# A change to a kernel

A Trainium2 kernel in raw Bass. Each change is traced through the code before it is run; then its result is given, and at the end why.

## The inputs

From the reference program:

~~~python
kernel_name = 'mk_conv_seq_d2_conv_nchw384_r2_53edb6'
~~~

The reference program's inputs, by name, type and shape:

~~~text
x: float32 [16, 192, 56, 56]
L0_conv_Wqkv: float32 [576, 192]
L0_conv_bqkv: float32 [576]
L0_conv_Wout: float32 [192, 192]
L0_conv_bout: float32 [192]
L0_conv_bias_table: float32 [169, 12]
L0_conv_rel_idx: int32 [49, 49]
L1_conv_dw_w: float32 [192, 1, 7, 7]
L1_conv_dw_b: float32 [192]
L1_conv_ln_g: float32 [192]
L1_conv_ln_b: float32 [192]
L1_conv_w1: float32 [192, 768]
L1_conv_b1: float32 [768]
L1_conv_grn_g: float32 [768]
L1_conv_grn_b: float32 [768]
L1_conv_w2: float32 [768, 192]
L1_conv_b2: float32 [192]
~~~

## The kernel

This version passes the check below. Parts that the changes do not touch are left out, as marked.

~~~python
from contextlib import ExitStack
import concourse.bass as bass
from concourse import mybir
F32, BF16, F16 = mybir.dt.float32, mybir.dt.bfloat16, mybir.dt.float16
I8, I32 = mybir.dt.int8, mybir.dt.int32
ALU = mybir.AluOpType
ACT = mybir.ActivationFunctionType
AX = mybir.AxisListType
RMAX = bass.bass_isa.ReduceOp.max
P = 128
IMG, C, HW = 16, 192, 56
TOK = HW * HW
CK = C // 2
NPART = 3
WS, NWIN = 7, HW // 7
N = WS * WS
HEADS, HD = 12, 16
# ... lines 18 to 23 left out
UP = UB * PAIRS
HM = HEADS * N
G, HG = 3, 4
# ... lines 27 to 32 left out
PITCH = 64
# ... lines 34 to 49 left out
def chain(eng, sem, start=0):
    count = [start]
    def link(ins):
        count[0] += 1
        ins.then_inc(sem, 1)
        eng.wait_ge(sem, count[0])
    link.count = count
# ... lines 57 to 62 left out
def setup(nc, a, ctx):
    s = Names()
    s.nc, s.a, s.ctx = nc, a, ctx
    s.sb = lambda n, sh, dt: ctx.enter_context(nc.sbuf_tensor(n, sh, dt))
    s.sem = lambda n: ctx.enter_context(nc.semaphore(n))
    s.dram = lambda n, sh, dt: nc.dram_tensor(n, sh, dt, kind=a.kind(n)).ap()
    s.sc = s.sb("scalars", [P, 24], F32)
    s.idf = s.sb("ident_f32", [P, P], F32)
    s.idb = s.sb("ident_bf16", [P, P], BF16)
    s.idh = s.sb("ident_f16", [P, P], F16)
    s.onesf = s.sb("ones_f32", [P, P], F32)
    s.wT = [s.sb("wqkvT0", [CK + NPART, FPAD], BF16), s.sb("wqkvT1", [CK, FPAD], BF16)]
    s.woT = [s.sb("woutT0", [CK + NPART, C], BF16), s.sb("woutT1", [CK, C], BF16)]
    s.sw = s.sb("scale_wqkv", [P, NCH], F32)
    s.swo = s.sb("scale_wout", [CK, 2], F32)
    s.syc = s.sb("scale_y", [CK, 2], F32)
    s.qk8 = s.sb("qk_quant_scale", [P, G], F32)
    s.bpart = s.sb("bias_products", [P, HM], F32)
    s.xq = s.dram("xq", [IMG, CK, 2, TOK], BF16)
    s.qd = s.dram("qd", [UNITS, C, 2, UP * N], BF16)
    s.kd = s.dram("kd", [UNITS, C, 2, PITCH * UP], BF16)
    s.vd = s.dram("vd", [UNITS, 2, N, UP, HEADS * (HD + 1)], F16)
    s.od = s.dram("od", [UNITS, 2, N, UP, 2, CK], F32)
    s.yd = s.dram("yd", [NCB, P, IMG, 2, CB, QP], F16)
    s.zd = s.dram("zd", [IMG, P, NCB, ROWP, CB], F32)
# ... lines 88 to 93 stand in the diff
def split_bias(link, v, parts, b, r):
    link(v.tensor_copy(parts(0), b))
    link(v.tensor_tensor(r, b, parts(0), ALU.subtract))
    link(v.tensor_copy(parts(1), r))
    link(v.tensor_tensor(r, r, parts(1), ALU.subtract))
    link(v.tensor_copy(parts(2), r))
def phase_input(s):
    nc = s.nc
    CHN, PART = 6, IMG * C * TOK // P
    W = PART // (2 * CHN)
    xv = s.a.x.rearrange("b c h w -> (b c h w)").rearrange("(p n) -> p n", p=P)
    with ExitStack() as c:
        sb = lambda n, sh, dt: c.enter_context(nc.sbuf_tensor(n, sh, dt))
        xb = [sb(f"x_chunk{k}", [P, W], F32) for k in range(2)]
        part = sb("x_max_part", [P, 2 * CHN], F32)
        wl = sb("w_rows", [P, NCH, C], F32)
        w8 = sb("w_int8", [P, NCH, C], I8)
        wx = sb("w_ext", [P, NCH, C + NPART], BF16)
        bq = sb("b_rows", [P, NCH], F32)
        br = sb("b_rest", [P, NCH], F32)
        wi = sb("w_inv", [P, NCH], F32)
        iw = sb("iw", [P, NCH], F32)
        pt = [c.enter_context(nc.psum_tensor(f"wT_psum{k}", [P, FPAD], BF16)) for k in range(2)]
# ... lines 117 to 119 left out
        blk = c.enter_context(nc.Block())
# ... lines 121 to 192 left out
def phase_qkv_range(s):
    nc = s.nc
    STEPS = NWIN * NCH
    with ExitStack() as c:
        sb = lambda n, sh, dt: c.enter_context(nc.sbuf_tensor(n, sh, dt))
# ... lines 198 to 205 left out
        ps = c.enter_context(nc.psum_tensor("qkv_psum", [P, 8, 512], F32))
        ld = [s.sem(f"xi_loaded{k}") for k in range(2)]
        st = [s.sem(f"xi_stored{k}") for k in range(2)]
        round8, quant, ones = s.sem("x_rounded"), s.sem("x_quantized"), s.sem("ones_rows")
# ... lines 210 to 212 left out
        blk = c.enter_context(nc.Block())
        pairs = s.xq.rearrange("(i k) p t n -> i k p t n", k=2)
        @blk.sync
        def _(sp):
            def load(i, first):
                for k in range(2):
                    image = bass.ds(2 * i + k, 1)
                    if not first:
                        sp.wait_ge(quant, 2 * i + k - 1)
                    sp.dma_start(xb[k][:], s.a.x[image].rearrange("b (t p) h w -> p (b t) (h w)", t=2)).then_inc(ld[k], 16)
                    if not first or k:
                        sp.wait_ge(quant, 2 * i + k)
                        before = pairs[bass.ds(i, 1), 0] if k else pairs[bass.ds(i - 1, 1), 1]
                        sp.dma_start(before.rearrange("b p t n -> (b p) t n"), xi[1 - k][0:CK]).then_inc(st[1 - k], 16)
            peeled(sp, IMG // 2, load)
            sp.wait_ge(quant, IMG)
            sp.dma_start(s.xq[IMG - 1], xi[1][0:CK]).then_inc(st[1], 16)
            for k in range(2):
                sp.wait_ge(st[k], 16 * IMG // 2)
        @blk.gpsimd
# ... lines 233 to 238 stand in the diff
        def _(act):
            def image(i, first):
                for k in range(2):
                    act.wait_ge(ld[k], 16 * i + 16)
                    if not (first and k == 0):
                        act.wait_ge(quant, 2 * i + k)
                    nc.scalar.activation(x8[:], xb[k][:], ACT.Copy, scale=col(s, INVX, CK)).then_inc(round8, 1)
                    act.wait_ge(round8, 2 * i + k + 1)
                    if not first:
                        act.wait_ge(st[k], 16 * i)
                        act.wait_ge(mm, NG * (2 * i + k - 1))
                    for t in range(2):
                        for wx in range(NWIN):
                            src = x8[:, t, :].rearrange("p (y w x) -> p y w x", w=NWIN, x=WS)[:, :, wx, :]
                            dst = xi[k][0:CK, t, :].rearrange("p (b o a n) -> p b o a n", b=NWIN, o=2, a=PAIRS)[:, :, wx % 2, wx // 2, :]
                            last = nc.scalar.copy(dst.rearrange("p b (y x) -> p b y x", x=WS), src.rearrange("p (b y) x -> p b y x", b=NWIN))
                    last.then_inc(quant, 1)
            peeled(act, IMG // 2, image)
        @blk.tensor
        def _(pe):
            pe.wait_ge(ones, 2)
# ... lines 260 to 274 left out
        def _(dve):
# ... lines 276 to 307 left out
            link(v.tensor_scalar(s.qk8[:], s.sw[:, 0:G], am3[:, 1:2], None, ALU.mult))
# ... lines 309 to 311 left out
def phase_qkv(s):
    nc = s.nc
    H1 = HD + 1
    with ExitStack() as c:
        sb = lambda n, sh, dt: c.enter_context(nc.sbuf_tensor(n, sh, dt))
# ... lines 317 to 320 left out
        sk = [sb(f"k_out{k}", [P, 2, 2, PITCH, UP], BF16) for k in range(2)]
# ... lines 322 to 324 left out
        pq = c.enter_context(nc.psum_tensor("qk_psum", [P, 4, 512], F32))
        pv = c.enter_context(nc.psum_tensor("v_psum", [P, 2, 2, 512], F32))
        ld = [s.sem(f"xu_loaded{k}") for k in range(2)]
        st = [s.sem(f"qkv_stored{k}") for k in range(2)]
        ones, vr, ch = s.sem("xu_ones"), s.sem("v_row_psum"), s.sem("p1b_chain")
        qmm, qev, qcv = s.sem("qk_product"), s.sem("qk_rounded"), s.sem("qk_placed")
        vmm, vev, vcv = s.sem("v_product"), s.sem("v_rounded"), s.sem("v_placed")
        blk = c.enter_context(nc.Block())
# ... lines 333 to 343 left out
        def _(pool):
            link = chain(pool, ones)
# ... lines 346 to 368 left out
        def _(pe):
            pe.wait_ge(ones, 6)
# ... lines 371 to 418 left out
        def _(dve):
# ... lines 420 to 426 left out
            dve.wait_ge(ones, 6)
# ... lines 428 to 442 left out
                                          q4[r0:r1, j, :].rearrange("p (o n) -> p o n", o=2)).then_inc(qcv, 1)
                        for j, r0, r1 in ((1, 64, P), (2, 0, P)):
                            v.tensor_copy(sk[k][r0:r1, j - 1, :, 0:N, 4 * b:4 * b + 4].rearrange("p o n a -> p o a n"),
                                          q4[r0:r1, j, :].rearrange("p (o a n) -> p o a n", o=2, a=PAIRS)).then_inc(qcv, 1)
            peeled(dve, IMG, unit)
def load_qk(s, eng, u, q, kt, sem):
    for o in range(2):
        src = s.kd[u].rearrange("u (g r) o n -> r (u g) o n", g=G)[:, :, o, :]
        eng.dma_start(kt[64 * o:64 * o + 64, :, o, :], src).then_inc(sem, 16)
        for h in range(HG):
            src = s.qd[u].rearrange("u (g h r) o n -> r (u g) h o n", g=G, h=HG)[:, :, h, o, :]
            p0 = 64 * o + HD * h
            eng.dma_start(q[p0:p0 + HD, :, h, :], src).then_inc(sem, 16)
NLOAD = 10
def qk_product(nc, out, q, kt, j):
    for g in range(G):
        last = nc.tensor.matmul(out[:, g, 0:HG * N], kt[:, g].rearrange("p o n -> p (o n)")[:, j::UP],
                                q[:, g, :, j * N:(j + 1) * N], start=True, stop=True)
    return last
def phase_range(s):
# ... lines 463 to 470 stand in the diff
        relf = sb("rel_f32", [P, N, N], F32)
        ioi = sb("iota_i", [P, 2], I32)
        iof = sb("iota_f", [P, 2], F32)
        tab = sb("bias_table_rows", [P, 2, HEADS], F32)
        bias = sb("bias", [P, HEADS, N], F32)
        b8 = sb("bias_int", [P, HEADS, N], I8)
        e8 = sb("ext_int", [P, HM], I8)
        bs = sb("bias_scale", [P, 2, HEADS], F32)
        ps = c.enter_context(nc.psum_tensor("range_psum", [P, 4, 4, 256], F32))
        ld = [s.sem(f"r_loaded{k}") for k in range(2)]
        zero, prod, emax, emin = s.sem("r_zeroed"), s.sem("pairs_multiplied"), s.sem("r_max"), s.sem("r_min")
        ch, small, iot, ohr, bp = s.sem("r_chain"), s.sem("rel_loaded"), s.sem("iota_done"), s.sem("onehot_ready"), s.sem("bias_psum")
        ar = s.sem("r_allreduce")
        NT = s.a.table.shape[0]
        blk = c.enter_context(nc.Block())
        @blk.sync
        def _(sp):
            sp.dma_start(rel[:], s.a.rel.unsqueeze(0).broadcast_to([P, N, N])).then_inc(small, 16)
# ... lines 489 to 495 stand in the diff
                    if not first:
                        sp.wait_ge(prod, UP * (2 * i + k - 1))
                    load_qk(s, sp, u, q[k], kt[k], ld[k])
# ... lines 499 to 506 stand in the diff
            nc.gpsimd.partition_all_reduce(bs[:, 1, :], bs[:, 0, :], P, RMAX).then_inc(ar, 1)
            pool.wait_ge(ch, 18)
            nc.gpsimd.partition_all_reduce(col(s, T1), col(s, T0), P, RMAX).then_inc(ar, 1)
            pool.wait_ge(ch, 33)
            nc.gpsimd.partition_all_reduce(col(s, T1), col(s, T0), P, RMAX).then_inc(ar, 1)
        @blk.tensor
        def _(pe):
            pe.wait_ge(ohr, 1)
            flat = ps[:].rearrange("p a b c -> p (a b c)")
            for m in range(N):
                o = m * HEADS if m < 42 else 512 + (m - 42) * HEADS
                for t in range(2):
                    for w in range(2):
                        last = nc.tensor.matmul(flat[64 * w:64 * w + 64, o:o + HEADS], oh[:, t, m, :], tab[:, t, :],
                                                start=t == 0, stop=t == 1, skip_group_check=True)
            last.then_inc(bp, 1)
            pe.wait_ge(ch, 6)
            def unit(i, first):
                for k in range(2):
                    pe.wait_ge(ld[k], 16 * NLOAD * (i + 1))
                    for j in range(UP):
                        if not (first and k == 0 and j < 4):
                            pe.wait_ge(emin, 32 * i + 16 * k + j - 3)
                        qk_product(nc, ps[:, j % 4], q[k], kt[k], j).then_inc(prod, 1)
            peeled(pe, IMG, unit)
        @blk.vector
        def _(dve):
# ... lines 534 to 552 left out
            dve.wait_ge(ar, 1)
# ... lines 554 to 559 left out
            def unit(i, first):
                for k in range(2):
                    for j in range(UP):
                        n = 16 * k + j
                        dve.wait_ge(prod, 32 * i + n + 1)
                        for e, op, done in ((ext[0], ALU.max, emax), (ext[1], ALU.min, emin)):
                            if not (first and n == 0):
                                dve.wait_ge(done, 32 * i + n)
                            v.tensor_tensor(e[:], ps[:, j % 4, 0:G, 0:HG * N], e[:], op).then_inc(done, 1)
# ... lines 569 to 575 left out
            dve.wait_ge(ar, 2)
# ... lines 577 to 587 left out
                link(v.tensor_tensor(ef, ef, bf, ALU.add))
            link(v.tensor_reduce(col(s, T0), ext[0][:], AX.XY, ALU.max, apply_absolute_value=True))
            link(v.tensor_reduce(col(s, T2), ext[1][:], AX.XY, ALU.max, apply_absolute_value=True))
            link(v.tensor_tensor(col(s, T0), col(s, T0), col(s, T2), ALU.max))
            dve.wait_ge(ar, 3)
            link(v.tensor_scalar(col(s, T1), col(s, T1), AMIN, None, ALU.max))
            link(v.tensor_scalar(col(s, S2), col(s, T1), 1.0 / QMAX, None, ALU.mult))
            link(v.reciprocal(col(s, T2), col(s, T1)))
            link(v.tensor_scalar(col(s, INV2), col(s, T2), QMAX, None, ALU.mult))
            link(v.tensor_tensor(col(s, RAT), col(s, SA), col(s, INV2), ALU.mult))
            link(v.memset(s.bpart[:], 0.0))
            for p0 in (0, 64):
                link(v.tensor_scalar(s.bpart[p0:p0 + N, :], bf[p0:p0 + N, :], s.sc[p0:p0 + N, INV2:INV2 + 1], OFF, ALU.mult, ALU.add))
PV0 = 4 * (HD + 1)
LAG_A2, LAG_MX, LAG_L, LAG_E, LAG_PV, LAG_N = 1, 2, 3, 4, 6, 7
def value_slot(j):
    return j % 2 * (UP // 2) + j // 2
def phase_attention(s):
    nc = s.nc
    H1 = HD + 1
    CHUNKS = [(0, 0), (128, 0), (256, 0), (384, 0), (HM - P, 512 - (HM - P))]
# ... lines 609 to 616 stand in the diff
        a2 = [sb(f"logit_int{k}", [P, HM], F16) for k in range(4)]
        nmx = [sb(f"neg_max{k}", [P, 5, 2], F16) for k in range(4)]
        e = [sb(f"exp{k}", [P, HM], F32) for k in range(2)]
        eh = [sb(f"exp_hi{k}", [P, 6, 2, 64], F16) for k in range(4)]
        el = [sb(f"exp_lo{k}", [P, 6, 2, 64], F16) for k in range(4)]
        rec = sb("sum_recip", [P, 24], F32)
        ost = sb("o_stat", [P, 1], F32)
        orun = sb("o_run", [P, 1], F32)
        pp = pb("p_psum", [P, 4, 256], F32)
        pt = pb("t_psum", [P, 8, P], F16)
        pl = pb("l_psum", [P, 2, 1024], F32)
        po = pb("o_psum", [P, 512], F32)
# ... lines 629 to 634 stand in the diff
        recd, ostd, ch, ar = s.sem("recip_done"), s.sem("o_stat_done"), s.sem("p4_chain"), s.sem("o_allmax")
        blk = c.enter_context(nc.Block())
        TAIL = UNITS * UP
        def steps(eng, step):
            def turn(i, first):
                for k in range(2):
                    for j in range(UP):
                        step(32 * i + 16 * k + j, 16 * k + j, lambda lag: not first or 16 * k + j >= lag)
            peeled(eng, IMG, turn)
            for j in range(LAG_N):
# ... lines 645 to 651 stand in the diff
                    sp.dma_start(s.od[bass.ds(u, 1)].rearrange("u h n j w f -> (u h) n j w f")[h], o[k][64 * h:64 * h + N]).then_inc(st[k], 16)
            def unit(i, first):
                for k in range(2):
                    u = bass.ds(2 * i + k, 1)
                    if not first:
                        sp.wait_ge(qk, UP * (2 * i + k - 1))
# ... lines 658 to 663 stand in the diff
                        store(2 * i + k - 2, k)
            peeled(sp, IMG, unit)
            for k in range(2):
                store(UNITS - 2 + k, k)
            for k in range(2):
                sp.wait_ge(st[k], 32 * IMG)
# ... lines 670 to 677 stand in the diff
                if stage(LAG_E):
                    r, m = (l - LAG_E) % 4, n - LAG_E
                    pool.wait_ge(hid, m + 1)
                    if stage(LAG_E + 4):
                        pool.wait_ge(pvd, m - 3)
                    src = e[r % 2][:].rearrange("p (a b n) -> p b a n", a=2, b=6)
                    for a in range(2):
                        last = nc.gpsimd.tensor_tensor(el[r][:, :, a, 0:N], src[:, :, a], eh[r][:, :, a, 0:N], ALU.subtract)
                    last.then_inc(lod, 1)
            steps(pool, step)
            pool.wait_ge(ch, 1)
# ... lines 689 to 695 stand in the diff
                        pe.wait_ge(a1d, n)
                    k, j = l // UP % 2, l % UP
                    if j == 0:
                        pe.wait_ge(ld[k], loaded(n, l))
                    qk_product(nc, pp, q[k], kt[k], j).then_inc(qk, 1)
                if stage(LAG_L):
                    m, r, bank = n - LAG_L, (l - LAG_L) % 4, (l - LAG_L) % 2
                    pe.wait_ge(mxd, m + 1)
                    if stage(LAG_L + 2):
                        pe.wait_ge(hid, m - 1)
                    nc.tensor.matmul(pl[:, bank, 0:512], s.idh[:], a2[r][:, 0:512], start=True, stop=False)
                    nc.tensor.matmul(pl[:, bank, 512:HM], s.idh[:], a2[r][:, 512:HM], start=True, stop=False)
                    for ci, (c0, skip) in enumerate(CHUNKS):
                        for w in range(2):
                            last = nc.tensor.matmul(pl[64 * w:64 * w + 64, bank, c0 + skip:c0 + P], nmx[r][:, ci, w:w + 1].broadcast_to([P, 64]),
                                                    s.idh[:, skip:P], start=False, stop=ci in (3, 4))
                    last.then_inc(lgd, 1)
                if stage(LAG_PV):
                    m, lm = n - LAG_PV, (l - LAG_PV) % (2 * UP)
                    k, j, r = lm // UP, lm % UP, lm % 4
# ... lines 716 to 720 left out
                    for b in range(6):
                        rhs = vt[k][:, :, value_slot(j), :].rearrange("p w (a b c) -> p a w b c", a=2, b=6)[:, :, :, b, :]
                        for x in (eh, el):
                            last = nc.tensor.matmul(po[:, b * PV0:(b + 1) * PV0], x[r][:, b].rearrange("p a n -> p (a n)"), rhs,
                                                    start=x is eh, stop=x is el)
# ... lines 726 to 734 left out
            def loaded(n, l, lag=0):
                m = n - lag - (l - lag) % (2 * UP)
                return 16 * NLOAD + m * (16 * NLOAD // 32)
            steps(pe, step)
        @blk.scalar
        def _(act):
            def step(n, l, stage):
                if stage(LAG_E):
                    m, r, bank = n - LAG_E, (l - LAG_E) % 4, (l - LAG_E) % 2
                    act.wait_ge(lgd, m + 1)
                    if stage(LAG_E + 2):
                        act.wait_ge(lod, m - 1)
                    if stage(LAG_E + 4):
                        act.wait_ge(pvd, m - 3)
                    nc.scalar.activation(e[r % 2][:], pl[:, bank, 0:HM], ACT.Exp, scale=col(s, S2))
                    nc.scalar.activation(eh[r][:].rearrange("p b a n -> p a b n")[:, :, :, 0:N],
                                         pl[:, bank, 0:HM].rearrange("p (a b n) -> p a b n", a=2, b=6), ACT.Exp, scale=col(s, S2)).then_inc(hid, 1)
                if stage(0):
                    act.wait_ge(qk, n + 1)
                    if stage(2):
# ... lines 755 to 767 stand in the diff
                    k, j = lm // UP, lm % UP
                    dve.wait_ge(pvd, m + 1)
                    if stage(LAG_N + 1):
                        dve.wait_ge(nrm, 2 * m)
                    if j == 0 and stage(LAG_N + 2 * UP):
                        dve.wait_ge(st[k], m - lm)
                    v.reciprocal(rec[:], po[:, 0:24 * H1].rearrange("p (x c) -> p x c", c=H1)[:, :, HD]).then_inc(recd, 1)
                if stage(LAG_MX):
                    m, r = n - LAG_MX, (l - LAG_MX) % 4
                    dve.wait_ge(td, m + 1)
                    if stage(LAG_MX + 4):
                        dve.wait_ge(lgd, m - 3)
                    v.tensor_reduce(nmx[r][:], pt[:, 0:5].rearrange("p c (w n) -> p c w n", w=2)[:, :, :, 0:N], AX.X, ALU.max,
                                    negate=True).then_inc(mxd, 1)
                if stage(LAG_N):
                    m, lm = n - LAG_N, (l - LAG_N) % (2 * UP)
                    k, j = lm // UP, lm % UP
                    dve.wait_ge(recd, m + 2)
                    for a in range(2):
                        rows = slice(64 * a, 64 * a + N)
                        src = po[rows, 0:6 * PV0].rearrange("p (b a w c) -> p b a w c", b=6, a=2, w=2)[:, :, a, :, 0:HD]
# ... lines 789 to 817 left out
            dve.wait_ge(ar, 1)
# ... lines 819 to 826 left out
def phase_project(s):
    nc = s.nc
    ROWS = HW + 2
    with ExitStack() as c:
        sb = lambda n, sh, dt: c.enter_context(nc.sbuf_tensor(n, sh, dt))
        pb = lambda n, sh, dt: c.enter_context(nc.psum_tensor(n, sh, dt))
        oi = [sb(f"o_in{k}", [P, UP, 2, CK], F32) for k in range(2)]
        oq = [sb(f"o_int{k}", [P, UP, 2, CK], F16) for k in range(2)]
        ot = [[sb(f"oT{t}_{k}", [CK + NPART * (t == 0), ROWS, PITCH], BF16) for t in range(2)] for k in range(2)]
        y = [sb(f"y_out{k}", [P, NCB, 2, CB, QP], F16) for k in range(2)]
        r = [sb(f"r_out{k}", [CK, 2, TOK], F32) for k in range(2)]
        wo, wo8, wx = sb("wo_rows", [CK, 2, C], F32), sb("wo_int8", [CK, 2, C], I8), sb("wo_ext", [CK, 2, C + NPART], BF16)
        bo, br, inv, am = (sb(n, [CK, 2], F32) for n in ("bo", "bo_rest", "wo_inv", "wo_amax"))
        c2, b2 = sb("res_const", [CK, 2], F32), sb("b2_rows", [CK, 2], F32)
        w2, gb = sb("w2_rows", [P, NF, C], F32), sb("grnb_rows", [P, NF], F32)
        dw, line = sb("dw_rows", [CK, 2, KW * KW], F32), sb("dw_line", [CK, 2, LINE], F32)
        lines = [sb(f"dw_line_{n}", [CK, 2, LINE], F16) for n in ("hi", "lo")]
        mp, ma = sb("y_part_max", [P, 2], F32), sb("y_all_max", [P, 2], F32)
        tick = sb("tick", [1, 3], F32)
        ysc, lsc = sb("y_scale", [P, 1], F32), sb("line_scale", [P, 1], F32)
        pt = pb("oT_psum", [P, 2, NWIN, P], F16)
        py = pb("y_psum", [P, 2, 512], F32)
        pr = pb("r_psum", [P, 2, 512], F32)
        pw = pb("wo_psum", [P, 2, 2, P], BF16)
        pc = pb("c2_psum", [P, 2], F32)
        wl, ones, wx_ready, wtp, wtd = s.sem("wo_loaded"), s.sem("p5_preset"), s.sem("wo_ext_ready"), s.sem("woT_psum"), s.sem("woT_done")
        ch, c2p, lst = s.sem("p5_chain"), s.sem("c2_psum_done"), s.sem("line_stored")
        ld = [s.sem(f"o_loaded{k}") for k in range(2)]
        sty = [s.sem(f"y_stored{k}") for k in range(2)]
# ... lines 856 to 862 stand in the diff
        NY = (QP + 1) // 2
        def images(eng, image):
            image(0, True, lambda k: True)
            with eng.Fori(1, IMG // 2 - 1) as i:
                image(i, False, lambda k: True)
            image(IMG // 2 - 1, False, lambda k: k == 0)
        blk = c.enter_context(nc.Block())
        @blk.sync
        def _(sp):
            for d, src in ((wo, s.a.wout.rearrange("(t p) c -> p t c", t=2)), (bo, s.a.bout.rearrange("(t p) -> p t", t=2)),
                           (b2, s.a.b2.rearrange("(t p) -> p t", t=2)), (w2, s.a.w2.rearrange("(f p) c -> p f c", f=NF)),
# ... lines 874 to 880 stand in the diff
                        u = 4 * i + 2 * k + hf
                        if not (first and k == 0):
                            sp.wait_ge(oqd, u - 1)
                        for h in range(2):
                            sp.dma_start(oi[hf][64 * h:64 * h + N], s.od[bass.ds(u, 1)].rearrange("u h n j w f -> (u h) n j w f")[h]).then_inc(ld[hf], 16)
            peeled(sp, IMG // 2, image)
        @blk.gpsimd
        def _(pool):
            link = chain(pool, ones)
# ... lines 890 to 898 stand in the diff
            nc.gpsimd.partition_all_reduce(ma[:], mp[:], P, RMAX).then_inc(ar, 1)
            pool.wait_ge(ch, LCH)
            for x in range(2):
                for t in range(2):
                    nc.gpsimd.dma_start(s.gd[x, t * CK:(t + 1) * CK, :], lines[x][:, t, :]).then_inc(lst, 16)
            def quantize(u, hf, first):
                pool.wait_ge(ld[hf], 16 * (u - hf) + 32)
                if not first:
                    pool.wait_ge(tr, UB * (u - 1))
                nc.gpsimd.tensor_tensor(tick[:, hf + 1:hf + 2], tick[:, 0:1], tick[:, 0:1], ALU.add)
                nc.gpsimd.tensor_scalar(oq[hf][:].rearrange("p j w f -> p (j w f)"), oi[hf][:].rearrange("p j w f -> p (j w f)"),
                                        col(s, INVO), OFF, ALU.mult, ALU.add).then_inc(oqd, 1)
            def image(i, first, has_next):
                for k in range(2):
                    m = 2 * i + k
                    if has_next(1):
                        for hf in range(2):
                            quantize(2 * m + 4 + hf, hf, False)
                    pool.wait_ge(ye, NY * (m + 1))
                    pool.wait_ge(re, 2 * NTC * (m + 1))
                    pool.dma_start(s.yd[:, :, bass.ds(m, 1)].rearrange("b p i x c q -> p (b i) (x c q)"),
                                   y[k][:].rearrange("p b x c q -> p b (x c q)")).then_inc(sty[k], 16)
                    pool.dma_start(s.rd[bass.ds(m, 1)].rearrange("i (t p) n -> (i p) t n", t=2), r[k][:]).then_inc(strr[k], 16)
            for u in range(4):
                quantize(u, u % 2, u < 2)
            images(pool, image)
            for k in range(2):
                pool.wait_ge(sty[k], 16 * IMG // 2)
                pool.wait_ge(strr[k], 16 * IMG // 2)
            pool.wait_ge(lst, 64)
        @blk.tensor
        def _(pe):
            pe.wait_ge(wx_ready, 1)
            for t in range(2):
                nc.tensor.transpose(pw[0:CK + NPART, 0, t, 0:CK], wx[:, t, 0:CK + NPART], s.idb[0:CK, 0:CK])
                last = nc.tensor.transpose(pw[0:CK, 1, t, 0:CK], wx[:, t, CK + NPART:], s.idb[0:CK, 0:CK])
            last.then_inc(wtp, 1)
            pe.wait_ge(wl, 16 * 6)
            for t in range(2):
                for f in range(NF):
# ... lines 939 to 945 stand in the diff
                    pe.wait_ge(oqd, 2 * m + hf + 1)
                if not early:
                    pe.wait_ge(otd, 2 * (NWIN * m + b - 1))
                for w in range(NWIN):
                    last = nc.tensor.transpose(pt[0:CK, b % 2, w, :], oq[hf][:, 4 * bb + w // 2, w % 2, :], s.idh[:])
                last.then_inc(tr, 1)
            for b in range(NWIN):
                band(0, b, b < 2)
            def image(i, first, has_next):
                for k in range(2):
                    m = 2 * i + k
                    pe.wait_ge(otd, 16 * (m + 1))
                    for x in range(NY):
                        if not (first and k == 0 and x < 2):
                            pe.wait_ge(ye, NY * m + x - 1)
                        for qq in range(2 * x, min(2 * x + 2, QP)):
                            for t in range(2):
                                rows = ot[k][t][:, ROWS - 2 * qq - 2:ROWS - 2 * qq, :].rearrange("p r x -> p (r x)")
                                last = nc.tensor.matmul(py[:, (x + k * NY) % 2, qq % 2 * C:(qq % 2 + 1) * C], rows, s.woT[t][:],
                                                        start=t == 0, stop=t == 1)
                        last.then_inc(ym, 1)
                        if x < 2 * NTC:
# ... lines 968 to 970 left out
                            for t in range(2):
                                last = nc.tensor.matmul(pr[0:CK, x % 2, 0:TCH], s.woT[t][:, mt * CK:(mt + 1) * CK],
                                                        backwards(ot[k][t], 8 * rr + 1, [[PITCH, 8], [1, HW]], CK + NPART * (t == 0)), start=t == 0, stop=t == 1)
# ... lines 974 to 980 left out
            def image(i, first):
                for k in range(2):
                    m = 2 * i + k
                    for x in range(NY):
                        act.wait_ge(ym, NY * m + x + 1)
                        if not first and x == 0:
                            act.wait_ge(sty[k], 16 * i)
                        nq = min(2, QP - 2 * x)
                        nc.scalar.activation(y[k][:, :, 0, :, 2 * x:2 * x + nq].rearrange("p b c q -> p q b c"),
                                             py[:, (x + k * NY) % 2, 0:nq * C].rearrange("p (q b c) -> p q b c", b=NCB, c=CB),
                                             ACT.Copy, scale=ysc[:]).then_inc(yh, 1)
                        if x == 2 * NTC:
                            break
                        act.wait_ge(rm, 2 * NTC * m + x + 1)
                        if not first and x == 0:
                            act.wait_ge(strr[k], 16 * i)
                        mt = x % 2
                        nc.scalar.activation(r[k][:, mt, x // 2 * TCH:(x // 2 + 1) * TCH], pr[0:CK, x % 2, 0:TCH], ACT.Identity,
                                             scale=s.syc[:, mt:mt + 1], bias=c2[:, mt:mt + 1]).then_inc(re, 1)
            peeled(act, IMG // 2, image)
# ... lines 1001 to 1006 stand in the diff
            link(v.tensor_scalar(am[:], am[:], AMIN, None, ALU.max))
            link(v.tensor_scalar(s.swo[:], am[:], 1.0 / QMAX, None, ALU.mult))
            link(v.reciprocal(inv[:], am[:]))
            link(v.tensor_scalar(inv[:], inv[:], QMAX, None, ALU.mult))
            for t in range(2):
                link(v.tensor_scalar(wo8[:, t, :], wo[:, t, :], inv[:, t:t + 1], None, ALU.mult))
            link(v.tensor_copy(wx[:, :, 0:CK], wo8[:, :, 0:CK]))
            link(v.tensor_copy(wx[:, :, CK + NPART:], wo8[:, :, CK:C]))
            link(v.tensor_scalar(s.syc[:], s.swo[:], col(s, SO, CK), None, ALU.mult))
            link(v.reciprocal(inv[:], s.syc[:]))
            link(v.tensor_tensor(bo[:], bo[:], inv[:], ALU.mult))
            link(v.memset(mp[:], 0.0))
            link(v.tensor_reduce(mp[0:CK, 0:1], bo[:], AX.X, ALU.max, apply_absolute_value=True))
            split_bias(link, v, lambda k: wx[:, :, CK + k], bo[:], br[:])
            v.tensor_scalar(am[:], am[:], 1.0, None, ALU.mult).then_inc(wx_ready, 1)
            dve.wait_ge(wtp, 1)
            link(v.tensor_copy(s.woT[0][:], pw[0:CK + NPART, 0, :, 0:CK]))
            v.tensor_copy(s.woT[1][:], pw[0:CK, 1, :, 0:CK]).then_inc(wtd, 1)
            link(v.memset(line[:], 0.0))
            low = LTOP - PITCH * (KW - 1) - (KW - 1)
            for t in range(2):
                last_w = dw[:, t, KW * KW - 1:KW * KW]
                back = bass.AP(last_w.tensor, last_w.offset, [list(last_w.ap[0]), [-KW, KW], [-1, KW]])
                first_w = line[:, t, low:low + 1]
                fwd = bass.AP(first_w.tensor, first_w.offset, [list(first_w.ap[0]), [PITCH, KW], [1, KW]])
                link(v.tensor_scalar(fwd, back, s.syc[:, t:t + 1], None, ALU.mult))
            dve.wait_ge(c2p, 1)
            link(v.tensor_tensor(c2[:], pc[0:CK, :], b2[:], ALU.add))
            link(v.tensor_reduce(mp[0:CK, 1:2], line[:], AX.XY, ALU.max, apply_absolute_value=True))
            assert link.count[0] == LMAX, link.count[0]
            dve.wait_ge(ar, 1)
            link(v.tensor_scalar(ma[:, 0:1], ma[:, 0:1], C * (QMAX + 1) ** 2, None, ALU.add))
            link(v.tensor_scalar(ma[:, 1:2], ma[:, 1:2], TINY, None, ALU.max))
            link(v.tensor_scalar(ma[:, 0:1], ma[:, 0:1], 1.0 / BIG, None, ALU.mult))
            link(v.tensor_scalar(ma[:, 1:2], ma[:, 1:2], 1.0 / WBIG, None, ALU.mult))
            link(v.reciprocal(ysc[:], ma[:, 0:1]))
            link(v.reciprocal(lsc[:], ma[:, 1:2]))
            link(v.tensor_tensor(s.cun[:], ma[:, 0:1], ma[:, 1:2], ALU.mult))
            link(v.tensor_scalar(line[:], line[:], lsc[0:CK], None, ALU.mult))
# ... lines 1046 to 1052 stand in the diff
                    dve.wait_ge(ym, NY * (m - 1))
                    dve.wait_ge(rm, 2 * NTC * (m - 1))
                for t in range(2):
                    src = pt[0:CK, b % 2, :, 64 * t:64 * t + N].rearrange("p w (y x) -> p w y x", x=WS)
                    dst = backwards(ot[k][t], 7 * b + 1, [[WS, NWIN], [PITCH, WS], [1, WS]], CK)
                    v.tensor_scalar(dst, src, OFF, None, ALU.subtract).then_inc(otd, 1)
            for b in range(NWIN):
                place(0, 0, b, True)
            def image(i, first, has_next):
                for k in range(2):
                    m = 2 * i + k
                    for x in range(NY):
                        dve.wait_ge(yh, NY * m + x + 1)
                        nq = min(2, QP - 2 * x)
                        for qq in range(nq):
                            part = y[k][:, :, :, :, 2 * x + qq]
                            last = v.scalar_tensor_tensor(part[:, :, 1], py[:, (x + k * NY) % 2, qq * C:(qq + 1) * C].rearrange("p (b c) -> p b c", c=CB),
                                                          ysc[:], part[:, :, 0], ALU.mult, ALU.subtract)
                        last.then_inc(ye, 1)
                        if has_next(k) and x % 2 == 0:
                            place(m + 1, 1 - k, x // 2, first and k == 0)
            images(dve, image)
def phase_conv(s):
    nc = s.nc
    D = 4
    with ExitStack() as c:
        sb = lambda n, sh, dt: c.enter_context(nc.sbuf_tensor(n, sh, dt))
# ... lines 1080 to 1083 left out
        ps = c.enter_context(nc.psum_tensor("conv_psum", [P, CB, 512], F32))
# ... lines 1085 to 1087 left out
        blk = c.enter_context(nc.Block())
# ... lines 1089 to 1141 left out
def phase_mlp(s):
# ... lines 1143 to 1147 left out
    with ExitStack() as c:
        sb = lambda n, sh, dt: c.enter_context(nc.sbuf_tensor(n, sh, dt))
        pb = lambda n, sh, dt: c.enter_context(nc.psum_tensor(n, sh, dt))
# ... lines 1151 to 1176 left out
        ch, pch, b1p, ar = s.sem("m_chain"), s.sem("exponents_set"), s.sem("b1_psum"), s.sem("m_allmax")
# ... lines 1178 to 1188 left out
        blk = c.enter_context(nc.Block())
# ... lines 1190 to 1239 left out
        def _(pool):
# ... lines 1241 to 1258 left out
            gp.partition_all_reduce(am[:], mx[:], P, RMAX).then_inc(ar, 1)
# ... lines 1260 to 1339 left out
        def _(act):
            def place(m, x):
                act.wait_ge(trd, NG * m + x + 1)
                src = pt[:, x % 2, 0:3 * GP * P].rearrange("p (k q x) -> p k q x", k=3, x=PITCH)[:, :, :, 0:HW]
# ... lines 1344 to 1385 left out
        def _(dve):
# ... lines 1387 to 1433 left out
            dve.wait_ge(ar, 1)
# ... lines 1435 to 1494 left out
                    stats(m, slot - TURN_STATS)
                for x in range(LG):
                    if TURN_NORM[x] == slot:
                        normalize(m, x, False)
            def turn(i, first, one, two, three):
                for n in range(NTC):
                    if two:
                        layernorm(i + 2, 2 * n)
                    result(i, 2 * n)
                    if two:
                        layernorm(i + 2, 2 * n + 1)
                    if one:
                        split(i + 1, n)
                    result(i, 2 * n + 1)
                if one:
                    response_norm(i + 1)
            turns(dve, turn)
PHASES = [phase_input, phase_qkv_range, phase_qkv, phase_range, phase_attention, phase_project, phase_conv, phase_mlp]
def program(nc, a, phases):
    with ExitStack() as ctx:
# ... lines 1515 to 1520 stand in the diff
    a.dww, a.dwb, a.lng, a.lnb, a.w1, a.b1, a.grng, a.grnb, a.w2, a.b2 = dww, dwb, lng, lnb, w1, b1, grng, grnb, w2, b2
    a.out, a.kind = out, lambda name: "Internal"
    program(nc, a, PHASES)
_INS = ["x", "L0_conv_Wqkv", "L0_conv_bqkv", "L0_conv_Wout", "L0_conv_bout", "L0_conv_bias_table", "L0_conv_rel_idx",
        "L1_conv_dw_w", "L1_conv_dw_b", "L1_conv_ln_g", "L1_conv_ln_b", "L1_conv_w1", "L1_conv_b1", "L1_conv_grn_g",
        "L1_conv_grn_b", "L1_conv_w2", "L1_conv_b2"]
def kernel(**inputs):
    import numpy as _np
    import concourse.bacc as _bacc
    from concourse import mybir as _mybir
    from concourse.bass_utils import run_bass_kernel_spmd as _run
    nc = _bacc.Bacc("TRN2", target_bir_lowering=False, num_devices=1)
    arrays, arguments = {}, []
    for name in _INS:
        arr = _np.ascontiguousarray(inputs[name])
        arrays[f"in_{name}_dram"] = arr
        arguments.append(nc.dram_tensor(f"in_{name}_dram", arr.shape, _mybir.dt.from_np(arr.dtype), kind="ExternalInput").ap())
    out = nc.dram_tensor("out_0_dram", (IMG, C, HW, HW), F32, kind="ExternalOutput").ap()
    build(nc, *arguments, out)
    r = _run(nc, [arrays], core_ids=[0])
    return r.results[0]["out_0_dram"]
~~~

## The check

Each version is built for the chip and then run in the instruction-level simulator with its race detector on. The run must end, and the outputs must be finite and agree with the reference within bounds. A version can fail by a data race, a semaphore race, a deadlock, NaN or inf, wrong values, a read of memory that it has not written, or a refusal by the build. The simulator fills memory that was never written with NaN and refuses most reads of bytes that still belong to an earlier tile. The race detector takes semaphore waits and drains, with what follows from them, as order. Queue order serves between TensorE's matmuls and transposes, except in the row-tile case below; on another engine it does not order a compute instruction's write after an earlier compute instruction's read, whatever the distance. It also counts as data races, when nothing orders them, two engines on one PSUM bank and 32-partition quadrant, reads included; two matmuls from different row tiles of one tiling mode into one bank and quadrant; and two Pool instructions in which different Q7 cores both read or both write the same 16 partitions, the cores being counted from each operand's start partition. A wait on an engine's compute instruction covers its earlier compute instructions. Most reads of SBUF or PSUM bytes last written under another tensor's name are refused, padding included.

## Change 1, to the kernel above

~~~diff
--- before.py
+++ after.py
@@ -88,6 +88,9 @@
     s.rd = s.dram("rd", [IMG, C, TOK], F32)
     s.gd = s.dram("gd", [2, C, LINE], F16)
     s.cun = s.sb("conv_unscale", [P, 1], F32)
+    s.shared = ctx.enter_context(ExitStack())
+    s.q = [s.shared.enter_context(nc.sbuf_tensor(f"q_diag{k}", [P, G, HG, UP * N], BF16)) for k in range(2)]
+    s.kt = [s.shared.enter_context(nc.sbuf_tensor(f"k_diag{k}", [P, G, 2, PITCH * UP], BF16)) for k in range(2)]
     return s
 def col(s, k, rows=P):
     return s.sc[0:rows, k:k + 1]
@@ -233,6 +236,9 @@
         def _(pool):
             for k in range(2):
                 nc.gpsimd.memset(xi[k][CK:CK + NPART], 1.0).then_inc(ones, 1)
+            pool.wait_ge(ones, 2)
+            for m in s.q + s.kt:
+                nc.gpsimd.memset(m[:], 0.0)
             pool.wait_ge(ch1, 12)
             nc.gpsimd.partition_all_reduce(s.sc[:, AMQ:AMQ + 3], am3[:], P, RMAX).then_inc(allmax, 1)
         @blk.scalar
@@ -463,8 +469,7 @@
     nc = s.nc
     with ExitStack() as c:
         sb = lambda n, sh, dt: c.enter_context(nc.sbuf_tensor(n, sh, dt))
-        q = [sb(f"r_q{k}", [P, G, HG, UP * N], BF16) for k in range(2)]
-        kt = [sb(f"r_k{k}", [P, G, 2, PITCH * UP], BF16) for k in range(2)]
+        q, kt = s.q, s.kt
         ext = [sb(n, [P, G, HG * N], F32) for n in ("p_max", "p_min")]
         oh = sb("onehot", [P, 2, N, PITCH], F32)
         rel = sb("rel_rows", [P, N, N], I32)
@@ -489,7 +494,6 @@
             sp.wait_ge(zero, 1)
             sp.dma_start(tab[:, 0, :], s.a.table[0:P, :]).then_inc(small, 16)
             sp.dma_start(tab[0:NT - P, 1, :], s.a.table[P:NT, :]).then_inc(small, 16)
-            sp.wait_ge(zero, 5)
             def unit(i, first):
                 for k in range(2):
                     u = bass.ds(2 * i + k, 1)
@@ -499,8 +503,7 @@
             peeled(sp, IMG, unit)
         @blk.gpsimd
         def _(pool):
-            for m in [tab] + q + kt:
-                nc.gpsimd.memset(m[:], 0.0).then_inc(zero, 1)
+            nc.gpsimd.memset(tab[:], 0.0).then_inc(zero, 1)
             for t in range(2):
                 nc.gpsimd.iota(ioi[:, t:t + 1], pattern=[[0, 1]], base=P * t, channel_multiplier=1).then_inc(iot, 1)
             pool.wait_ge(ch, 8)
@@ -609,8 +612,7 @@
     with ExitStack() as c:
         sb = lambda n, sh, dt: c.enter_context(nc.sbuf_tensor(n, sh, dt))
         pb = lambda n, sh, dt: c.enter_context(nc.psum_tensor(n, sh, dt))
-        q = [sb(f"a_q{k}", [P, G, HG, UP * N], BF16) for k in range(2)]
-        kt = [sb(f"a_k{k}", [P, G, 2, PITCH * UP], BF16) for k in range(2)]
+        q, kt = s.q, s.kt
         vt = [sb(f"a_v{k}", [P, 2, UP, HEADS * H1], F16) for k in range(2)]
         o = [sb(f"a_o{k}", [P, UP, 2, CK], F32) for k in range(2)]
         a1 = [sb(f"attn_int{k}", [P, HM], I8) for k in range(2)]
@@ -629,6 +631,7 @@
         ld = [s.sem(f"a_qk_loaded{k}") for k in range(2)]
         lv = [s.sem(f"a_v_loaded{k}") for k in range(2)]
         st = [s.sem(f"a_stored{k}") for k in range(2)]
+        vzero = s.sem("a_values_zeroed")
         zero, qk, a1d, a2d = s.sem("a_preset"), s.sem("a_qk_done"), s.sem("a1_done"), s.sem("a2_done")
         td, mxd, lgd = s.sem("transposed"), s.sem("max_done"), s.sem("logits_done")
         hid, lod, pvd, nrm = s.sem("hi_done"), s.sem("lo_done"), s.sem("pv_done"), s.sem("norm_done")
@@ -645,7 +648,6 @@
                 step(TAIL + j, j, lambda lag: lag > j)
         @blk.sync
         def _(sp):
-            sp.wait_ge(zero, 16)
             def store(u, k):
                 sp.wait_ge(ostd, u + 1)
                 for h in range(2):
@@ -658,6 +660,8 @@
                     load_qk(s, sp, u, q[k], kt[k], ld[k])
                     if not first:
                         sp.wait_ge(pvd, UP * (2 * i + k - 1))
+                    else:
+                        sp.wait_ge(vzero, k + 1)
                     for w in range(2):
                         sp.dma_start(vt[k][64 * w:64 * w + N, w], s.vd[bass.ds(2 * i + k, 1)].rearrange("u o n j f -> (u o) n j f")[w]).then_inc(lv[k], 16)
                     if not first:
@@ -670,8 +674,6 @@
         @blk.gpsimd
         def _(pool):
             link = chain(pool, zero)
-            for m in q + kt + vt + o:
-                link(nc.gpsimd.memset(m[:], 0.0))
             for m, x in [(m, 1.0) for m in eh] + [(m, 0.0) for m in el]:
                 link(nc.gpsimd.memset(m[:], x))
             def step(n, l, stage):
@@ -689,7 +691,7 @@
             nc.gpsimd.partition_all_reduce(col(s, T1), orun[:], P, RMAX).then_inc(ar, 1)
         @blk.tensor
         def _(pe):
-            pe.wait_ge(zero, 16)
+            pe.wait_ge(zero, 8)
             def step(n, l, stage):
                 if stage(0):
                     if stage(1):
@@ -755,13 +757,15 @@
                         act.wait_ge(a2d, n - 1)
                     nc.scalar.activation(a1[l % 2][:].rearrange("p (g n) -> p g n", g=G), pp[:, 0:G, 0:HG * N], ACT.Copy,
                                          scale=col(s, CP)).then_inc(a1d, 1)
-            act.wait_ge(zero, 16)
+            act.wait_ge(zero, 8)
             steps(act, step)
         @blk.vector
         def _(dve):
             v = nc.vector
             v.memset(orun[:], 0.0).then_inc(recd, 1)
-            dve.wait_ge(zero, 16)
+            for m in vt + o:
+                v.memset(m[:], 0.0).then_inc(vzero, 1)
+            dve.wait_ge(vzero, 4)
             def step(n, l, stage):
                 if stage(LAG_N):
                     m, lm = n - LAG_N, (l - LAG_N) % (2 * UP)
@@ -856,7 +860,7 @@
         strr = [s.sem(f"r_stored{k}") for k in range(2)]
         oqd, tr, otd = s.sem("o_quantized"), s.sem("o_transposed"), s.sem("oT_placed")
         ym, yh, ye, rm, re = s.sem("y_product"), s.sem("y_hi_done"), s.sem("y_lo_done"), s.sem("residual_product"), s.sem("r_evacuated")
-        ar = s.sem("y_allmax")
+        ar, otz = s.sem("y_allmax"), s.sem("oT_zeroed")
         def backwards(image, row, steps, rows):
             at = image[0:rows, ROWS - 1 - row, PITCH - 1:PITCH]
             return bass.AP(at.tensor, at.offset, [list(at.ap[0])] + [[-x, n] for x, n in steps])
@@ -874,7 +878,7 @@
                            (gb, s.a.grnb.rearrange("(f p) -> p f", f=NF)), (dw, s.a.dww.rearrange("(t p) o y x -> p t (o y x)", t=2))):
                 with nc.allow_non_contiguous_dma(reason="a few short vectors"):
                     sp.dma_start(d[:], src).then_inc(wl, 16)
-            sp.wait_ge(ones, 9)
+            sp.wait_ge(ones, 3)
             def image(i, first):
                 for k in range(2):
                     for hf in range(2):
@@ -890,9 +894,7 @@
             link(nc.gpsimd.memset(tick[:], 0.0))
             for k in range(2):
                 link(nc.gpsimd.memset(oi[k][:], 0.0))
-            for k in range(2):
-                for t in range(2):
-                    link(nc.gpsimd.memset(ot[k][t][:], 0.0))
+            pool.wait_ge(otz, 4)
             for k in range(2):
                 link(nc.gpsimd.memset(ot[k][0][CK:CK + NPART, 1:HW + 1, PITCH - HW:PITCH], 1.0))
             pool.wait_ge(ch, LMAX)
@@ -939,7 +941,7 @@
                     last = nc.tensor.matmul(pc[0:CK, t:t + 1], w2[:, f, t * CK:(t + 1) * CK], gb[:, f:f + 1], start=f == 0, stop=f == NF - 1)
             last.then_inc(c2p, 1)
             pe.wait_ge(wtd, 1)
-            pe.wait_ge(ones, 9)
+            pe.wait_ge(ones, 5)
             def band(m, b, early):
                 hf, bb = b // UB, b % UB
                 if bb == 0:
@@ -1001,6 +1003,9 @@
         @blk.vector
         def _(dve):
             v = nc.vector
+            for k in range(2):
+                for t in range(2):
+                    v.memset(ot[k][t][:], 0.0).then_inc(otz, 1)
             link = chain(dve, ch)
             dve.wait_ge(wl, 16 * 6)
             link(v.tensor_reduce(am[:], wo[:], AX.X, ALU.max, apply_absolute_value=True))
@@ -1046,7 +1051,7 @@
             link(v.tensor_copy(lines[0][:], line[:]))
             link(v.tensor_tensor(lines[1][:], line[:], lines[0][:], ALU.subtract))
             assert link.count[0] == LCH, link.count[0]
-            dve.wait_ge(ones, 9)
+            dve.wait_ge(ones, 5)
             def place(m, k, b, early):
                 dve.wait_ge(tr, NWIN * m + b + 1)
                 if not early and b == 0:
@@ -1515,6 +1520,8 @@
         s = setup(nc, a, ctx)
         for phase in phases:
             phase(s)
+            if phase is phase_attention:
+                s.shared.close()
 def build(nc, x, wqkv, bqkv, wout, bout, table, rel, dww, dwb, lng, lnb, w1, b1, grng, grnb, w2, b2, out):
     a = Names()
     a.x, a.wqkv, a.bqkv, a.wout, a.bout, a.table, a.rel = x, wqkv, bqkv, wout, bout, table, rel
~~~

### Trace

1. Hunks in order.
 - `setup`: adds `s.shared`, `s.q` (2 × `[P, G, HG, UP * N]` BF16) and `s.kt` (2 × `[P, G, 2, PITCH * UP]` BF16), live from setup.
 - `phase_qkv_range`, Pool: adds `wait_ge(ones, 2)` and four memsets without increments.
 - `phase_range`: local `q`, `kt` become the shared ones; SP's `wait_ge(zero, 5)` goes; Pool zeroes only `tab`.
 - `phase_attention`: shared `q`, `kt`; new `vzero`; SP loses `wait_ge(zero, 16)` and gains `wait_ge(vzero, k + 1)`; Pool keeps the `eh`/`el` memsets; PE and ACT wait for 8; DVE zeroes `vt` and `o`, then waits for `vzero` 4.
 - `phase_project`: new `otz`; the `ot` memsets move from Pool to DVE; waits on `ones` go from 9 to 3 (SP) and 5 (PE, DVE); Pool waits for `otz` 4.
 - `program`: `s.shared.close()` after `phase_attention`.

2. Space and lifetime. With `UP` = 16 (`i` steps by 32 in `32 * i + 16 * k + j`), one q is 3·4·16·49·2 = 18816 bytes and one kt is 3·2·64·16·2 = 12288, together 62208 bytes per partition for both pairs. `phase_range` and `phase_attention` already held exactly that, so their totals stand. The new load falls on the first three phases. `phase_input` shows two chunks of 6272 floats (50176 bytes) and about 7 KB of weight rows. `phase_qkv_range` needs two images of 25088 bytes, 6272 for the int8 image and about 25088 for `xi`; that is 106624, or 168832 with the shared ones, before lines 198 to 205's remaining tensors and about 8 KB of residents. `phase_qkv` shows 16384 for `sk` and hidden unit-sized buffers. The usable space is about 208 KiB by the Trainium skill's SBUF page. The hidden tensors prevent an exact total, but nothing printed comes near the limit.

3. Does the early release disturb the allocator or leave a user? The shared tensors follow `s.cun`, and each phase has its own `with ExitStack()`, left before `close()`. They are therefore the top allocations when freed. The later `ctx` exit closes an empty stack. No printed line of the project phase or later reads `s.q` or `s.kt`. Closed.

4. New Pool memsets in `phase_qkv_range`. The two preceding Pool writes are `memset(xi[k][CK:CK + NPART], 1.0)`, starting at partition 96, counted as core 0. A memset of 128 partitions has core 6 writing 96 to 111. Could two different cores write the same partitions with no order? `pool.wait_ge(ones, 2)` stands between them; both `xi` memsets must have completed, and two increments make exactly 2. The four new memsets all start at partition 0, so core k keeps its own 16 partitions. `partition_all_reduce(s.sc[:, AMQ:AMQ + 3], am3[:], ...)` also starts its operands at partition 0, and follows `wait_ge(ch1, 12)`. No conflict.

5. Do those zeros reach `phase_range` in order, having no increment of their own? The all-reduce after them on Pool increments `allmax`, and a wait on an engine's compute instruction covers its earlier compute instructions. Moreover two `nc.Block()` ends lie before `load_qk` in `phase_range`, the same phase boundary on which every reuse of SBUF between phases stands. The exact DVE wait on `allmax` is in left-out lines. Between the phases the tensors stay allocated, so `phase_qkv` cannot overlay them, and the name under which they are read is the name under which they were written.

6. Contents in `phase_range`. `load_qk` writes `kt[64 * o:64 * o + 64, :, o, :]` and, for h = 0..3, `q[p0:p0 + HD, :, h, :]` with p0 = 0, 16, 32, 48 and 64, 80, 96, 112. Only the diagonal blocks are touched, over their whole free extent; all the rest stays zero. The matmul reads all 128 partitions, each byte zeroed or loaded. Trip i=0, k=0 needs no reader wait; k=1 uses the other buffer; i=1, k=0 waits for `prod` ≥ 16, the end of unit 0; i=15, k=1 waits for 16·30 = 480, the end of unit 29, which used buffer 1. Unchanged and right.

7. `zero` in `phase_range` now reaches 1. The printed waits on it are SP's `wait_ge(zero, 1)` before the `tab` loads; the wait for 5 is removed. A hidden waiter for more cannot be seen. Pool's next instructions are the iotas, also from partition 0.

8. Shared buffers on entering `phase_attention`. SP loads `q[0]` at once. Are the zeros still valid and the old readers done? PE of `phase_range` read both buffers up to the Block's end and DVE waited on `prod` for every product; each load had been awaited by `pe.wait_ge(ld[k], ...)`. The second phase's `load_qk` addresses the same diagonal blocks, so off-diagonal zeros survive. The new `ld` semaphores start separately: 160 after unit 0, as `NLOAD` = 10. Closed.

9. Counts of `zero` in attention. Before: 8 memsets for q, kt, vt, o and 8 for eh, el, total 16. Now 4 + 4 = 8 through `chain`, each linked. PE and ACT wait for 8, and those cover `eh` (ACT writes, PE reads) and `el` (PE reads). DVE no longer waits on `zero`; its printed work uses `pp`-derived integers, `pt`, `po`, `o`, `rec` and `nmx`, none zeroed by Pool now.

10. `vt`. DVE issues memsets vt[0], vt[1], o[0], o[1], with `vzero` 1, 2, 3, 4. SP in i=0 passes k=0 at 1 and k=1 at 2, so each DMA write follows its own buffer's zeroing. The VectorE queue is strict FIFO by the Trainium skill's PSUM page, so value k + 1 belongs to memset k. For i ≥ 1 the `pvd` branch is taken. Does PE see the zero rows 49 to 63 and the off-diagonal window blocks? Its wait for the loaded values lies in lines 716 to 720, left out. Independently, `pe.wait_ge(mxd, m + 1)` at `LAG_L` waits on a DVE reduction issued after all four memsets, and it precedes step m's PV product. That closes it.

11. `o`. Its writer in normalization is DVE after `dve.wait_ge(vzero, 4)`; SP's store follows `ostd`. Pool and ACT steps as printed never write `o`. The wait is on increments already issued ahead of it on the same queue, so it cannot block. `recd` still receives only the `orun` memset before the steps, keeping `m + 2` right.

12. `phase_project`, counts. Pool links tick (1), oi[0] (2), oi[1] (3), waits for `otz` 4, then writes two ones strips (4, 5). SP needs only zeroed `oi` before its partial-row loads: 3 is that point. PE and DVE wait for 5, the whole chain. Hidden cross-core danger: oi from partition 0, strips from partition 96; `chain` waits after every link, so order exists.

13. `ot`. The DVE memsets are its first instructions, `otz` reaches 4 with no dependency; Pool's strips overwrite zeros only after that. DVE's `place` follows `ones` ≥ 5, which follows `otz` 4. PE's reads follow `otd` and `ones`, so borders and strips are covered. Cycle check: DVE memsets first, Pool next, then Pool waits for `ch` from DVE, DVE for `wl` from SP; SP issued those loads before its `ones` wait. No cycle.

14. The asserts on `LMAX` and `LCH`: `chain(dve, ch)` is created after the new memsets and they increment `otz`, so `link.count` is unchanged. Two added semaphores are small beside the 256 on the core, of which some are reserved, though the full count cannot be formed since several phases' lists are hidden. BF16, F16 and F32 zero memsets in SBUF are legal on VectorE and Pool.

15. Weighing. No printed line yields a fault. The riskiest new access is the attention load into `q`, `kt` with no local wait: its zeros come from the `phase_qkv_range` memsets ahead of `allmax` and the Block ends, and `load_qk` rewrites only the diagonal. The next is the partition-96 Pool hazard, closed by `pool.wait_ge(ones, 2)`. Remaining doubt is space in the early phases and hidden waiters. The forecast is a pass.

Verdict before the run: it passes the check (chance of passing: 90 in 100).

### Result

The version passed the check.

## Why change 1 passed

A near version failed with a data race:

~~~text
RaceCondition: Serialization hazard (Pool instruction with Q7 core 0 writing SBUF partitions 96-111 then Pool instruction with Q7 core 6 writing SBUF partitions 96-111): the earlier instruction is Pool instruction #16 and engine Pool is only synchronized with Pool instructions through #14 when the current instruction issues; two Q7 cores both reading, or both writing, the same 16 SBUF partitions at the same time can corrupt data and hang the Pool engine (seen on trn2 hardware). Make the Pool engine wait for the earlier instruction's completion before it issues the current one.
Earlier instruction:
[cut]
~~~

From that version to this one:

~~~diff
--- before.py
+++ after.py
@@ -237,4 +237,5 @@
             for k in range(2):
                 nc.gpsimd.memset(xi[k][CK:CK + NPART], 1.0).then_inc(ones, 1)
+            pool.wait_ge(ones, 2)
             for m in s.q + s.kt:
                 nc.gpsimd.memset(m[:], 0.0)
@@ -648,5 +649,4 @@
         @blk.sync
         def _(sp):
-            sp.wait_ge(vzero, 4)
             def store(u, k):
                 sp.wait_ge(ostd, u + 1)
@@ -661,4 +661,6 @@
                     if not first:
                         sp.wait_ge(pvd, UP * (2 * i + k - 1))
+                    else:
+                        sp.wait_ge(vzero, k + 1)
                     for w in range(2):
                         sp.dma_start(vt[k][64 * w:64 * w + N, w], s.vd[bass.ds(2 * i + k, 1)].rearrange("u o n j f -> (u o) n j f")[w]).then_inc(lv[k], 16)
~~~

The riskiest spot is Pool's queue in `phase_qkv_range`. `memset(xi[k][CK:CK + NPART], 1.0)` starts at partition 96, so Q7 core 0 writes there. The new `memset(m[:], 0.0)` over `s.q + s.kt` starts at partition 0, so core 6 writes 96 to 111. Queue order does not hold one Q7 core back for another. `pool.wait_ge(ones, 2)` does: the two xi memsets give exactly 2 increments.

The near version lacked that line. Its message names core 0, then core 6, both writing partitions 96-111, with Pool synchronized only through #14 while the earlier instruction is #16. The pair is likely the second xi memset and the first shared memset. The other differing lines only replace SP's `wait_ge(vzero, 4)` by `wait_ge(vzero, k + 1)` before the first loads into each `vt` buffer, and touch no Pool order. The deciding rule, cores counted from the operand's start, comes from the message and the check. The GPSIMD page adds that consecutive Pool instructions are no barrier between cores.

In the kernel before the change, no full-height memset followed there; the next printed Pool instruction stood behind `pool.wait_ge(ch1, 12)`.

The shared zeros hold because `load_qk` writes only diagonal blocks in both phases, and `s.shared.close()` comes after `phase_attention`.

On a chip. No chip run of this version is shown, and a pass in the simulator leaves that open.

The trace in hindsight. The forecast was right. Step 4 decided it: it found cores 0 and 6 on partitions 96 to 111 and closed this with the `ones` wait, the place where the near version fails. Step 2 is false in a sum: "that is 106624, or 168832 with the shared ones". Its own terms, 50176 + 6272 + 25088, give 81536, and 143744 with 62208 added. The conclusion about space stands. Step 2 also rested on left-out tensors, steps 5 and 7 on left-out waiters; the pass settles space, and shows no fault from those waiters in the simulator. Step 12 rightly found the same start-96 risk in `phase_project` closed by `chain`; recounted, tick, two `oi` and two strips give 5.

To carry over. When a full-height Pool instruction is added after one whose operand starts at another partition, count the Q7 cores from each start and look for a wait on the earlier instruction's completion between them.
